# A change to a kernel

A Trainium2 kernel in raw Bass. Each change is traced through the code before it is run; then its result is given, and at the end why.

## The inputs

From the reference program:

~~~python
kernel_name = 'mk_gnn_ffn_d1_gnn_r32_f92a8b'
_drawn_inputs = setup_inputs
def setup_inputs(seed: int=0):
    np.random.seed(seed)
    _w = jnp.asarray
    def _rec_inputs():
        import jax
        import jax.numpy as jnp
        _gk = jax.random.key(seed)
        x = -0.0003019 + 1 * jax.random.normal(jax.random.fold_in(_gk, 1), (10000, 1024), jnp.float32)
        src = jax.random.randint(jax.random.fold_in(_gk, 2), (5000,), 0, 10000, jnp.int32)
        dst = jnp.minimum((10000 * jax.random.uniform(jax.random.fold_in(_gk, 3), (5000,)) ** 2.0).astype(jnp.int32), 9999)
        _o = jnp.argsort(dst, stable=True)
        src = src[_o]
        dst = dst[_o]
        return (x, src, dst)
    x, src, dst = _rec_inputs()
    def _L0_gnn_setup():
        import jax, jax.numpy as jnp
        import numpy as np
        N = 625
        E = 10000
        D_IN = 1024
        D_OUT = 1024
        key = jax.random.key(seed)
        k1, k2, k3, k4 = jax.random.split(key, 4)
        x = jax.random.normal(k1, (N, D_IN), dtype=jnp.float32)
        edge_index = jax.random.randint(k2, (2, E), 0, N, dtype=jnp.int64)
        W = jax.random.normal(k3, (D_OUT, D_IN), dtype=jnp.float32) * (1.0 / np.sqrt(D_IN))
        b = jax.random.normal(k4, (D_OUT,), dtype=jnp.float32) * 0.01
        return {'x': x, 'edge_index': edge_index, 'W': W, 'b': b}
    _L0_gnn_all = _L0_gnn_setup()
    _L0_gnn_in = {k: v for k, v in _L0_gnn_all.items() if k in ('W', 'b')}
    del _L0_gnn_all
    def _L0_ffn_setup():
        import jax, jax.numpy as jnp
        import numpy as np
        B, S, D = (8, 128, 1024)
        E, R, K = (6, 16, 2)
        key = jax.random.key(seed)
        ks = jax.random.split(key, 9)
        sc = 0.02
        return {'x': jax.random.normal(ks[0], (B, S, D), jnp.float32), 'base_W': jax.random.normal(ks[1], (D, D), jnp.float32) * sc, 'base_b': jax.random.normal(ks[2], (D,), jnp.float32) * sc, 'shared_A': jax.random.normal(ks[3], (R, D), jnp.float32) * sc, 'shared_B': jax.random.normal(ks[4], (D, R), jnp.float32) * sc, 'routed_A': jax.random.normal(ks[5], (E, R, D), jnp.float32) * sc, 'routed_B': jax.random.normal(ks[6], (E, D, R), jnp.float32) * sc, 'router_W': jax.random.normal(ks[7], (E, D), jnp.float32) * sc, 'router_b': jax.random.normal(ks[8], (E,), jnp.float32) * sc}
    _L0_ffn_all = _L0_ffn_setup()
    _L0_ffn_in = {k: v for k, v in _L0_ffn_all.items() if k in ('base_W', 'base_b', 'shared_A', 'shared_B', 'routed_A', 'routed_B', 'router_W', 'router_b')}
    del _L0_ffn_all
    return {'x': x, 'src': src, 'dst': dst, 'L0_gnn_W': _L0_gnn_in['W'], 'L0_gnn_b': _L0_gnn_in['b'], 'L0_ffn_base_W': _L0_ffn_in['base_W'], 'L0_ffn_base_b': _L0_ffn_in['base_b'], 'L0_ffn_shared_A': _L0_ffn_in['shared_A'], 'L0_ffn_shared_B': _L0_ffn_in['shared_B'], 'L0_ffn_routed_A': _L0_ffn_in['routed_A'], 'L0_ffn_routed_B': _L0_ffn_in['routed_B'], 'L0_ffn_router_W': _L0_ffn_in['router_W'], 'L0_ffn_router_b': _L0_ffn_in['router_b']}
def setup_inputs(seed=0):
    import zlib
    import numpy as np
    out = dict(_drawn_inputs(seed))
    spreads = {}
    factors = {'L0_gnn_b': 7.577,
     'L0_ffn_base_b': 4.218,
     'L0_ffn_router_W': 7.87,
     'L0_ffn_router_b': 200.0}
    for name, (base, spread) in spreads.items():
        noise = np.random.default_rng([zlib.crc32(name.encode()), seed]).standard_normal(out[name].shape)
        drawn = base * np.exp(spread * noise) if base else spread * noise
        out[name] = jnp.asarray(drawn.astype(out[name].dtype))
    for name, factor in factors.items():
        out[name] = (out[name] * factor).astype(out[name].dtype)
    return out
~~~

## The kernel

This version passes the check below. Parts that the changes do not touch are left out, as marked.

~~~python
from contextlib import ExitStack
import concourse.bass as bass
from concourse import mybir
F32 = mybir.dt.float32
F32R = mybir.dt.float32r
BF16 = mybir.dt.bfloat16
I32 = mybir.dt.int32
U32 = mybir.dt.uint32
ALU = mybir.AluOpType
ACT = mybir.ActivationFunctionType
AX = mybir.AxisListType
P = 128
N = 10000
D = 1024
E = 5000
TILES = -(-N // P)
NPAD = TILES * P
CHUNKS = -(-E // P)
EPAD = CHUNKS * P
KB = D // P
HALF = 512
EXPERTS, RANK, TOPK = 6, 16, 2
ROUTED = RANK
LOGITS = RANK * (EXPERTS + 1)
HCOLS = LOGITS + EXPERTS
KLOW = LOGITS + 1
LN_EPS = 1e-5
GATE_EPS = 1e-6
GROUP = HALF // TILES
GROUPS = -(-CHUNKS // GROUP)
SPILLW = D + 1
FAR = 20000
class Chain:
    def __init__(self, sem, per):
        self.sem, self.per, self.tile, self.at = sem, per, 0, 0
    def start(self, tile):
        self.tile, self.at = tile, 0
    def link(self, eng, ins):
        self.at += 1
        ins.then_inc(self.sem, 1)
        eng.wait_ge(self.sem, self.tile * self.per + self.at)
    def end(self):
        assert self.at == self.per, (self.at, self.per)
class Step:
    def __init__(self, k, q):
        self.k, self.q, self.i = k, q, 2 * k + q
    def has(self, a):
        return not isinstance(self.i, int) or 0 <= self.i + a < TILES
    def tile(self, a):
        return self.i + a
    def par(self, a):
        return (self.q + a) % 2
    def half(self, a):
        return self.k + (self.q + a) // 2
def pipeline(eng, body, first, last):
    a, b = 2, TILES - 2
    b -= (b - a) % 2
    for i in range(first, a):
        body(Step(i // 2, i % 2))
    with eng.Fori(a // 2, b // 2) as k:
        body(Step(k, 0))
        body(Step(k, 1))
    for i in range(b, last + 1):
        body(Step(i // 2, i % 2))
def gnn_ffn(nc, x, src, dst, w_t, b, base_t, a_t, b_low, router_b, out, deg_dram, spill_dram):
    with ExitStack() as ctx:
        def sem(name):
            return ctx.enter_context(nc.semaphore(name))
        def bank(name):
            return ctx.enter_context(nc.psum_tensor(name, [P, HALF], F32))
        base = -(-nc.sbuf_base // 64) * 64
        at = [base]
        size = {F32: 4, F32R: 4, I32: 4, U32: 4, BF16: 2}
        def place(name, shape, dt, offset=None):
            n = size[dt]
            for s in shape[1:]:
                n *= s
            here = at[0] if offset is None else offset
            if offset is None:
                at[0] += -(-n // 32) * 32
            return nc.alloc_sbuf_tensor_at(name, shape, dt, offset=here), here
        def sb(name, shape, dt, offset=None):
            return place(name, shape, dt, offset)[0]
        w_hi = sb("w_hi", [P, KB, D], F32R)
# ... lines 85 to 105 left out
        xg = sb("xg", [P, D], F32)
# ... lines 107 to 109 left out
        ident = sb("ident", [P, P], F32)
        iota = sb("iota", [P, P], F32)
        sel = sb("sel", [P, P], F32R)
        rb_rows = sb("rb_rows", [P, EXPERTS], F32)
        before = sb("before", [P, EXPERTS, EXPERTS], F32)
# ... lines 115 to 117 left out
        tick = sb("tick", [P, 1], F32)
        tick_pool = sb("tick_pool", [P, 1], F32)
        row_now = sb("row_now", [P, 1], U32)
        neg_half = sb("neg_half", [P, 4], F32)
        pin = sb("pin", [P, 4], F32)
        pw = sb("pw", [P, 4], F32)
        st = sb("st", [P, 4, 6], F32)
        mv = sb("mv", [P, 2, 2], F32)
        scale = sb("scale", [P, 2], F32)
        shift = sb("shift", [P, 2], F32)
        dis = [sb(f"dis{q}", [P, 1], F32) for q in range(2)]
        ds = sb("ds", [P, 1], F32)
        sty = sb("sty", [P, 2, 6], F32)
        mvy = sb("mvy", [P, 2], F32)
        piny = sb("piny", [P, 1], F32)
        rstdy = sb("rstdy", [P, 1], F32)
        lg = sb("lg", [P, EXPERTS], F32)
        lg_max = sb("lg_max", [P, 1], F32)
        ex = sb("ex", [P, EXPERTS], F32)
        ex_sum = sb("ex_sum", [P, 1], F32)
        gate = sb("gate", [P, EXPERTS], F32)
        above = sb("above", [P, EXPERTS, EXPERTS], F32)
        tied = sb("tied", [P, EXPERTS, EXPERTS], F32)
        place_of = sb("place_of", [P, EXPERTS], F32)
        wt = sb("wt", [P, EXPERTS], F32)
        wt_sum = sb("wt_sum", [P, 1], F32)
        hs = sb("hs", [P, KLOW], F32)
        hs_hi = sb("hs_hi", [KLOW, P], F32R)
        hs_lo = sb("hs_lo", [KLOW, P], F32R)
        spill_flag = sb("spill_flag", [1, 1], I32)
        print("SBUF left", nc.sbuf_usable_end - at[0], "shared", shared_end - shared_at)
        slab = at[0] - base
        at[0] = shared_at
        hot_tile = sb("hot_tile", [P, CHUNKS, TILES], BF16)
        hot_local, o = place("hot_local", [P, CHUNKS, P], BF16)
        hot_slot = sb("hot_slot", [P, CHUNKS, P], BF16, o)
        slot_vals, o = place("slot_vals", [P, CHUNKS, 3, TILES], BF16)
        carry = sb("carry", [TILES, CHUNKS, TILES], F32, o)
        prod = sb("prod", [P, GROUP, TILES], F32)
        slots = sb("slots", [P, 3, TILES], F32)
        iota_i = sb("iota_i", [P, P], I32)
        src_i = sb("src_i", [P, CHUNKS], I32)
        dst_i = sb("dst_i", [P, CHUNKS], I32)
        parts_i = sb("parts_i", [P, 4, CHUNKS], I32)
        parts = sb("parts", [P, 4, CHUNKS], F32)
        vals = sb("vals", [P, 3, CHUNKS], F32)
        pos = sb("pos", [P, CHUNKS], F32)
        pos_max = sb("pos_max", [P, 1], F32)
        ones = sb("ones", [P, CHUNKS], F32)
# ... lines 167 to 173 left out
        ctx.enter_context(nc.sbuf_tensor("slab", [P, slab // 4 + 16], F32))
        bt = [bank(f"bt{h}") for h in range(2)]
        bg = [bank(f"bg{h}") for h in range(2)]
        bo = [bank(f"bo{h}") for h in range(2)]
        bh = bank("bh")
        bm = bank("bm")
# ... lines 180 to 185 left out
        deg_stored, out_stored = sem("deg_stored"), sem("out_stored")
# ... lines 187 to 191 left out
        deg_ok, slots_hot_ok, slots_done = sem("deg_ok"), sem("slots_hot_ok"), sem("slots_done")
        max_ok, max_done, tables_ok = sem("max_ok"), sem("max_done"), sem("tables_ok")
        edge_chain = sem("edge_chain")
        row_copied, stats_ok, rstd_ok, scales_ok = (sem("row_copied"), sem("stats_ok"),
                                                    sem("rstd_ok"), sem("scales_ok"))
        g_ok, g_hi_ok, g_lo_ok, self_ok, self_full = (sem("g_ok"), sem("g_hi_ok"), sem("g_lo_ok"),
                                                      sem("self_ok"), sem("self_full"))
        sum_done, u_ok, ut_done, u_hi_ok, u_lo_ok = (sem("sum_done"), sem("u_ok"), sem("ut_done"),
                                                     sem("u_hi_ok"), sem("u_lo_ok"))
        prep_chain = sem("prep_chain")
        sum_chain = sem("sum_chain")
        first_done, y_ok, ystats_ok, rstdy_ok, z_ok = (sem("first_done"), sem("y_ok"),
                                                       sem("ystats_ok"), sem("rstdy_ok"),
                                                       sem("z_ok"))
        y_chain = sem("y_chain")
        zt_done, z_hi_ok, z_lo_ok, h_done, logits_ok, exp_ok = (
            sem("zt_done"), sem("z_hi_ok"), sem("z_lo_ok"), sem("h_done"), sem("logits_ok"),
            sem("exp_ok"))
        hs_ok, hst_done, hs_hi_ok, hs_lo_ok, second_done, out_ok = (
            sem("hs_ok"), sem("hst_done"), sem("hs_hi_ok"), sem("hs_lo_ok"), sem("second_done"),
            sem("out_ok"))
        route_chain, route_last, xb_ok = sem("route_chain"), sem("route_last"), sem("xb_ok")
        def rows(t):
            return bass.ds(t * P, P)
        block = ctx.enter_context(nc.Block())
        @block.sync
        def _(sp):
            sp.dma_start(src_i[:], src.rearrange("(p c) -> p c", c=CHUNKS)).then_inc(edges_in, 16)
            sp.dma_start(dst_i[:], dst.rearrange("(p c) -> p c", c=CHUNKS)).then_inc(edges_in, 16)
            for k in range(KB):
                sp.dma_start(w_raw[:, k, :], w_t[k * P:(k + 1) * P, :]).then_inc(w_in[k], 16)
            for q in range(2):
                sp.dma_start(xb[q][:], x[q * P:(q + 1) * P, :]).then_inc(x_in[q], 16)
            sp.dma_start(b_rows[:], b.partition_broadcast(P)).then_inc(rows_in, 16)
            sp.dma_start(rb_rows[:], router_b.partition_broadcast(P)).then_inc(rows_in, 16)
            for k in range(KB):
                sp.dma_start(base_raw[:, k, :], base_t[k * P:(k + 1) * P, :]) \
                    .then_inc(base_in[k], 16)
            sp.dma_start(a_raw[:], a_t.rearrange("(k p) n -> p k n", p=P)).then_inc(a_in, 16)
            sp.dma_start(bl_raw[:], b_low).then_inc(bl_in, 16)
            sp.wait_ge(deg_ok, 1)
            sp.dma_start(deg_dram.rearrange("(t p) a -> t (p a)", p=P), deg_t[:]) \
                .then_inc(deg_stored, 16)
            def step(s):
                if s.has(-2):
                    sp.wait_ge(out_ok, 2 * (s.tile(-2) + 1))
                    sp.dma_start(out[rows(s.tile(-2)), :], y[s.par(-2)][:]).then_inc(out_stored, 16)
                if s.has(2):
                    sp.wait_ge(y_ok, 2 * (s.tile(0) + 1))
                    sp.dma_start(xb[s.par(2)][:], x[rows(s.tile(2)), :]) \
                        .then_inc(x_in[s.par(2)], 16)
            pipeline(sp, step, 0, TILES + 1)
            sp.wait_ge(deg_stored, 16)
            sp.wait_ge(out_stored, 16 * TILES)
        @block.gpsimd
        def _(pool):
            nc.gpsimd.memset(ident[:], 0.0).then_inc(zeroed, 1)
            nc.gpsimd.memset(low_b[:], 1.0).then_inc(zeroed, 1)
            nc.gpsimd.memset(before[:], 1.0).then_inc(zeroed, 1)
            nc.gpsimd.iota(iota_i[:], pattern=[[1, P]], base=0, channel_multiplier=0) \
                .then_inc(consts, 1)
            pool.wait_ge(zeroed, 3)
            nc.gpsimd.affine_select(out=ident[:], in_=ident[:], compare_op=ALU.not_equal, fill=1.0,
                                    base=0, pattern=[[-1, P]], channel_multiplier=1) \
# ... lines 256 to 259 left out
            nc.gpsimd.affine_select(out=before[:], in_=before[:], compare_op=ALU.is_gt, fill=0.0,
                                    base=0, pattern=[[1, EXPERTS], [-1, EXPERTS]],
                                    channel_multiplier=0).then_inc(consts, 1)
            nc.gpsimd.memset(ones_b[:], 1.0).then_inc(consts, 1)
            nc.gpsimd.memset(tick_pool[:], 1.0)
            nc.gpsimd.memset(ones[:], 1.0).then_inc(consts, 1)
            nc.gpsimd.memset(neg_half[:], -0.5).then_inc(consts, 1)
            nc.gpsimd.memset(pin[:], 1.0).then_inc(consts, 1)
            nc.gpsimd.memset(hs[:], 1.0).then_inc(consts, 1)
            for k in range(KB):
                pool.wait_ge(w_in[k], 16)
                pool.wait_ge(w_hi_ok, k + 1)
                nc.gpsimd.tensor_tensor(w_lo[:, k, :], w_raw[:, k, :], w_hi[:, k, :].bitcast(F32),
                                        ALU.subtract).then_inc(w_lo_ok, 1)
            for k in range(KB):
                pool.wait_ge(base_in[k], 16)
                pool.wait_ge(rest_hi_ok, k + 1)
                nc.gpsimd.tensor_tensor(base_lo[:, k, :], base_raw[:, k, :],
                                        base_hi[:, k, :].bitcast(F32), ALU.subtract) \
                    .then_inc(rest_lo_ok, 1)
            pool.wait_ge(a_in, 16)
            pool.wait_ge(bl_in, 16)
            pool.wait_ge(rest_hi_ok, KB + 2)
            nc.gpsimd.tensor_tensor(a_lo[:], a_raw[:], a_hi[:].bitcast(F32), ALU.subtract) \
                .then_inc(rest_lo_ok, 1)
            nc.gpsimd.tensor_tensor(bl_lo[:], bl_raw[:], bl_hi[:].bitcast(F32), ALU.subtract) \
                .then_inc(rest_lo_ok, 1)
            def gather(t):
                nc.gpsimd.tensor_copy(row_now[:], slot_row[:, bass.ds(t, 1)]).then_inc(row_copied, 1)
                nc.gpsimd.tensor_copy(pin[:, 2:3], deg_col[:, bass.ds(t, 1)]) \
                    .then_inc(row_copied, 1)
                pool.wait_ge(row_copied, 2 * (t + 1))
                nc.gpsimd.tensor_tensor(tick_pool[:], tick_pool[:], tick_pool[:], ALU.mult)
                nc.gpsimd.indirect_dma_start(
                    xg[:], None, x, bass.IndirectOffsetOnAxis(ap=row_now[:, 0:1], axis=0),
                    bounds_check=N - 1, oob_is_err=False).then_inc(rows_gathered, 16)
                nc.gpsimd.indirect_dma_start(
                    pin[:, 3:4], None, deg_dram,
                    bass.IndirectOffsetOnAxis(ap=row_now[:, 0:1], axis=0),
                    bounds_check=N - 1, oob_is_err=False).then_inc(degs_gathered, 16)
            pool.wait_ge(tables_ok, 1)
            pool.wait_ge(deg_stored, 16)
            nc.gpsimd.memset(xg[:], 0.0).then_inc(consts, 1)
            pool.wait_ge(consts, 10)
            gather(0)
            def step(s):
                if s.has(1):
                    n = s.tile(1)
                    pool.wait_ge(degs_gathered, 16 * (n + 1))
                    pool.wait_ge(stats_ok, n + 1)
                    if not (isinstance(n, int) and n == 0):
                        pool.wait_ge(scales_ok, n)
                        pool.wait_ge(sum_done, n)
                    nc.gpsimd.tensor_tensor(pw[:], pin[:], neg_half[:], ALU.pow) \
                        .then_inc(rstd_ok, 1)
                    pool.wait_ge(self_ok, 2 * (n + 1))
                    pool.sem_inc(self_full, 1)
                if s.has(2):
                    f = s.tile(2)
                    pool.wait_ge(g_hi_ok, f)
                    pool.wait_ge(g_lo_ok, 2 * f)
                    pool.wait_ge(rstd_ok, f)
                    gather(f)
                if s.has(0):
                    c = s.tile(0)
                    pool.wait_ge(ystats_ok, c + 1)
                    nc.gpsimd.tensor_tensor(rstdy[:], piny[:], neg_half[:, 0:1], ALU.pow) \
                        .then_inc(rstdy_ok, 1)
            pipeline(pool, step, -1, TILES - 1)
        @block.scalar
        def _(act):
            for k in range(KB):
                act.wait_ge(w_in[k], 16)
                nc.scalar.activation(w_hi[:, k, :], w_raw[:, k, :], ACT.Copy).then_inc(w_hi_ok, 1)
            for k in range(KB):
# ... lines 335 to 341 left out
            def prepare(s):
                n = s.tile(1)
# ... lines 344 to 347 left out
                nc.scalar.activation(u[:, 0:D], xb[s.par(1)][:], ACT.Identity,
                                     bias=shift[:, 0:1], scale=scale[:, 0:1]).then_inc(self_ok, 1)
                nc.scalar.activation(u[:, D:D + 1], dis[s.par(1)][:], ACT.Copy) \
                    .then_inc(self_ok, 1)
                act.wait_ge(g_ok, n + 1)
                if not first:
                    act.wait_ge(sum_done, n)
                nc.scalar.activation(g_hi[:], xg[:], ACT.Copy).then_inc(g_hi_ok, 1)
            def step(s):
                if s.has(1):
                    prepare(s)
                if s.has(-1):
                    p = s.tile(-1)
# ... lines 361 to 370 left out
                if s.has(1):
                    n = s.tile(1)
# ... lines 373 to 379 left out
                if s.has(-1):
                    p = s.tile(-1)
                    act.wait_ge(hst_done, p + 1)
                    nc.scalar.activation(hs_hi[:], bm[0:KLOW, 0:P], ACT.Copy).then_inc(hs_hi_ok, 1)
            pipeline(act, step, -1, TILES)
        @block.tensor
        def _(pe):
            pe.wait_ge(hot_ok, 1)
            pe.wait_ge(consts, 9)
            for c in range(CHUNKS):
                last = nc.tensor.matmul(bo[0][0:TILES, c:c + 1], hot_tile[:, c, :], ones_b[:],
                                        start=True, stop=True)
            last.then_inc(counts_done, 1)
            pe.wait_ge(hot_ok, 2)
            for c in range(CHUNKS):
                nc.tensor.matmul(bh[0:TILES, 0:P], hot_tile[:, c, :], hot_local[:, c, :],
                                 start=(c == 0), stop=(c == CHUNKS - 1)).then_inc(deg_done, 1)
            for c in range(CHUNKS):
                nc.tensor.matmul(bm[:, 0:TILES], hot_local[:, c, :], hot_tile[:, c, :],
                                 start=(c == 0), stop=(c == CHUNKS - 1)).then_inc(deg_done, 1)
            pe.wait_ge(carry_ok, 1)
            banks = [bt[0], bt[1], bg[0], bg[1]]
            for g in range(GROUPS):
                c0, c1 = g * GROUP, min((g + 1) * GROUP, CHUNKS)
                if g >= len(banks):
                    pe.wait_ge(prefix_used, g - len(banks) + 1)
                ps = banks[g % len(banks)][:, 0:(c1 - c0) * TILES]
                nc.tensor.matmul(ps, low_b[:], hot_tile[:, c0:c1, :].rearrange("p c t -> p (c t)"),
                                 start=True, stop=False)
                pe.wait_ge(consts_cast, 2)
                nc.tensor.matmul(ps, ones_rows[:],
                                 carry[:, c0:c1, :].rearrange("p c t -> p (c t)"),
                                 start=False, stop=True).then_inc(prefix_done, 1)
            pe.wait_ge(slots_hot_ok, 1)
            for c in range(CHUNKS):
                last = nc.tensor.matmul(bo[1][:, 0:3 * TILES], hot_slot[:, c, :],
                                        slot_vals[:, c, :, :].rearrange("p v t -> p (v t)"),
                                        start=(c == 0), stop=(c == CHUNKS - 1))
            last.then_inc(slots_done, 1)
            pe.wait_ge(max_ok, 1)
            nc.tensor.transpose(bo[0][0:1, 0:P], pos_max[:], ident[:]).then_inc(max_done, 1)
            def product(ps, hi, lo, m_hi, m_lo, n, ends):
                for k in range(KB):
                    nc.tensor.matmul(ps, hi[:, k, :], m_hi[:, k, n], start=(k == 0), stop=False)
                    nc.tensor.matmul(ps, hi[:, k, :], m_lo[:, k, n], start=False, stop=False)
                    last = nc.tensor.matmul(ps, lo[:, k, :], m_hi[:, k, n], start=False,
                                            stop=(ends and k == KB - 1))
                return last
            def transposes(of, done):
                for h in range(2):
                    for k in range(4):
                        last = nc.tensor.transpose(bt[h][:, k * P:(k + 1) * P],
                                                   of[:, (4 * h + k) * P:(4 * h + k + 1) * P],
                                                   ident[:])
                    last.then_inc(done, 1)
            def step(s):
                if s.has(0):
                    c = s.tile(0)
                    pe.wait_ge(u_hi_ok, 2 * (c + 1))
                    pe.wait_ge(u_lo_ok, 2 * (c + 1))
                    if not s.has(-1):
                        pe.wait_ge(w_hi_ok, KB)
                        pe.wait_ge(w_lo_ok, KB)
                    else:
                        pe.wait_ge(y_ok, 2 * c)
                    product(bg[0][:], u_hi, u_lo, w_hi, w_lo, slice(0, HALF), True) \
                        .then_inc(first_done, 1)
                if s.has(-1):
                    p = s.tile(-1)
                    pe.wait_ge(z_ok, p + 1)
                    transposes(z, zt_done)
                if s.has(0):
                    product(bg[1][:], u_hi, u_lo, w_hi, w_lo, slice(HALF, D), True) \
                        .then_inc(first_done, 1)
                if s.has(-1):
                    p = s.tile(-1)
                    pe.wait_ge(z_hi_ok, 2 * (p + 1))
                    pe.wait_ge(z_lo_ok, 2 * (p + 1))
                    if not s.has(-2):
                        pe.wait_ge(rest_hi_ok, KB + 2)
                        pe.wait_ge(rest_lo_ok, KB + 2)
                    else:
                        pe.wait_ge(hs_ok, p)
                    product(bh[:, 0:HCOLS], z_hi, z_lo, a_hi, a_lo, slice(0, HCOLS), True) \
                        .then_inc(h_done, 1)
                if s.has(1):
                    n = s.tile(1)
                    pe.wait_ge(g_hi_ok, n + 1)
                    pe.wait_ge(g_lo_ok, 2 * (n + 1))
                    if s.has(-2):
                        pe.wait_ge(hs_lo_ok, s.tile(-1))
# ... lines 471 to 474 left out
                    nc.tensor.matmul(bm[:, HALF - 2:HALF - 1], sel[:].bitcast(F32), pw[:, 3:4],
                                     start=True, stop=True).then_inc(sum_done, 1)
                if s.has(-1):
                    if s.has(-2):
                        pe.wait_ge(out_ok, 2 * s.tile(-1))
                    product(bo[0][:], z_hi, z_lo, base_hi, base_lo, slice(0, HALF), False)
                if s.has(1):
                    pe.wait_ge(u_ok, s.tile(1) + 1)
                    transposes(u, ut_done)
                if s.has(-1):
                    p = s.tile(-1)
                    pe.wait_ge(hs_ok, p + 1)
                    nc.tensor.transpose(bm[0:KLOW, 0:P], hs[:], ident[:]).then_inc(hst_done, 1)
                    product(bo[1][:], z_hi, z_lo, base_hi, base_lo, slice(HALF, D), False)
                    pe.wait_ge(hs_hi_ok, p + 1)
                    pe.wait_ge(hs_lo_ok, p + 1)
                    for h in range(2):
                        half = slice(h * HALF, (h + 1) * HALF)
# ... lines 493 to 498 left out
        def _(dve):
            edge = Chain(edge_chain, 10 ** 6)
            edge.start(0)
            def link(ins):
                edge.link(dve, ins)
            dve.wait_ge(consts, 9)
            nc.vector.memset(ones_rows[:], 1.0).then_inc(consts_cast, 1)
            nc.vector.tensor_copy(iota[:], iota_i[:]).then_inc(consts_cast, 1)
            dve.wait_ge(edges_in, 32)
            for v, (of, op, by) in enumerate([(src_i, ALU.logical_shift_right, 7),
# ... lines 509 to 514 left out
            def hot(o, of, width):
                return nc.vector.tensor_tensor(
                    o, of.unsqueeze(2).to_broadcast([P, CHUNKS, width]),
                    iota[:, 0:width].unsqueeze(1).to_broadcast([P, CHUNKS, width]), ALU.is_equal)
            hot(hot_tile[:], parts[:, 0, :], TILES).then_inc(hot_ok, 1)
            hot(hot_local[:], parts[:, 1, :], P).then_inc(hot_ok, 1)
            dve.wait_ge(counts_done, 1)
            link(nc.vector.tensor_copy(counts[:], bo[0][0:TILES, 0:CHUNKS]))
# ... lines 523 to 536 left out
            for g in range(GROUPS):
# ... lines 538 to 540 left out
                ins = nc.vector.tensor_tensor(prod[:, 0:c1 - c0, :],
                                              ps.rearrange("p (c t) -> p c t", t=TILES),
                                              hot_tile[:, c0:c1, :], ALU.mult)
                ins.then_inc(prefix_used, 1)
                dve.wait_ge(prefix_used, g + 1)
                link(nc.vector.tensor_reduce(pos[:, c0:c1], prod[:, 0:c1 - c0, :], AX.X, ALU.add))
            nc.vector.tensor_reduce(pos_max[:], pos[:], AX.X, ALU.max).then_inc(max_ok, 1)
            link(nc.vector.tensor_scalar(vals[:, 0, :], parts[:, 2, :], 1.0, None, ALU.add))
            link(nc.vector.tensor_copy(vals[:, 1, :], parts[:, 3, :]))
            link(nc.vector.tensor_scalar(vals[:, 2, :], parts[:, 1, :], 1.0, None, ALU.add))
            for v in range(3):
                link(nc.vector.tensor_tensor(
                    slot_vals[:, :, v, :], hot_tile[:],
                    vals[:, v, :].unsqueeze(2).to_broadcast([P, CHUNKS, TILES]), ALU.mult))
            hot(hot_slot[:], pos[:], P).then_inc(slots_hot_ok, 1)
            dve.wait_ge(slots_done, 1)
            link(nc.vector.tensor_copy(slots[:], bo[1][:, 0:3 * TILES]
                                       .rearrange("p (v t) -> p v t", t=TILES)))
            link(nc.vector.scalar_tensor_tensor(slots[:, 0, :], slots[:, 0, :], float(P),
                                                slots[:, 1, :], ALU.mult, ALU.add))
            link(nc.vector.tensor_scalar(slots[:, 1, :], slots[:, 0, :], float(P), float(FAR),
                                         ALU.is_lt, ALU.mult))
            link(nc.vector.scalar_tensor_tensor(slot_row[:], slots[:, 0, :], -float(P),
                                                slots[:, 1, :], ALU.add, ALU.add))
            link(nc.vector.tensor_scalar(slot_node[:], slots[:, 2, :], -1.0, None, ALU.add))
            dve.wait_ge(max_done, 1)
            link(nc.vector.tensor_reduce(pos_max[0:1, :], bo[0][0:1, 0:P], AX.X, ALU.max))
            nc.vector.tensor_scalar(spill_flag[:], pos_max[0:1, :], float(P), None, ALU.is_ge) \
                .then_inc(tables_ok, 1)
            prep = Chain(prep_chain, 6)
            sums_c = Chain(sum_chain, 1)
            yc = Chain(y_chain, 3)
            route = Chain(route_chain, 12)
            def prepare(s):
                n = s.tile(1)
                prep.start(n)
                xt = xb[s.par(1)]
                dve.wait_ge(x_in[s.par(1)], 16 * (s.half(1) + 1))
                for h in range(2):
                    prep.link(dve, nc.vector.bn_stats(st[:, h, :], xt[:, h * HALF:(h + 1) * HALF]))
                dve.wait_ge(rows_gathered, 16 * (n + 1))
                for h in range(2):
                    prep.link(dve, nc.vector.bn_stats(st[:, 2 + h, :],
                                                      xg[:, h * HALF:(h + 1) * HALF]))
                nc.vector.memset(tick[:], 0.0)
                nc.vector.bn_aggr(mv[:, 0, :], st[:, 0:2, :].rearrange("p a b -> p (a b)"))
                prep.link(dve, nc.vector.bn_aggr(mv[:, 1, :],
                                                 st[:, 2:4, :].rearrange("p a b -> p (a b)")))
                nc.vector.tensor_scalar(pin[:, 0:2], mv[:, :, 1], LN_EPS, None, ALU.add) \
                    .then_inc(stats_ok, 1)
                dve.wait_ge(rstd_ok, n + 1)
                if s.has(0):
                    dve.wait_ge(self_ok, 2 * n)
                prep.link(dve, nc.vector.tensor_tensor(scale[:], pw[:, 0:2], pw[:, 2:4], ALU.mult))
                nc.vector.tensor_copy(dis[s.par(1)][:], pw[:, 2:3])
                nc.vector.scalar_tensor_tensor(shift[:], mv[:, :, 0], -1.0, scale[:], ALU.mult,
                                               ALU.mult).then_inc(scales_ok, 1)
                prep.end()
                dve.wait_ge(scales_ok, n + 1)
                nc.vector.tensor_scalar(xg[:], xg[:], scale[:, 1:2], shift[:, 1:2], ALU.mult,
                                        ALU.add).then_inc(g_ok, 1)
                if s.has(0):
                    dve.wait_ge(sum_done, n)
                nc.vector.tensor_scalar(sel[:], iota[:], slot_node[:, bass.ds(n, 1)], None,
                                        ALU.is_equal).then_inc(g_lo_ok, 1)
                dve.wait_ge(g_hi_ok, n + 1)
                nc.vector.tensor_tensor(g_lo[:], xg[:], g_hi[:].bitcast(F32), ALU.subtract) \
                    .then_inc(g_lo_ok, 1)
            def low_parts(s, a, hi, lo, hi_ok, lo_ok):
                for h in range(2):
                    dve.wait_ge(hi_ok, 2 * s.tile(a) + h + 1)
                    nc.vector.tensor_tensor(lo[:, 4 * h:4 * h + 4, :],
                                            bt[h][:].rearrange("p (k n) -> p k n", n=P),
                                            hi[:, 4 * h:4 * h + 4, :].bitcast(F32),
                                            ALU.subtract).then_inc(lo_ok, 1)
            def finish(s):
                t = s.tile(-2)
                for h in range(2):
                    half = slice(h * HALF, (h + 1) * HALF)
                    dve.wait_ge(second_done, 2 * t + h + 1)
                    yh = y[s.par(-2)][:, half]
                    nc.vector.tensor_tensor(yh, bo[h][:], yh, ALU.add).then_inc(out_ok, 1)
            def make_y(s):
                c = s.tile(0)
# ... lines 625 to 640 left out
            def make_z(s):
                c = s.tile(0)
                dve.wait_ge(rstdy_ok, c + 1)
                nc.vector.tensor_scalar(z[:], y[s.par(0)][:], mvy[:, 0:1], rstdy[:], ALU.subtract,
                                        ALU.mult).then_inc(z_ok, 1)
            def choose(s):
                p = s.tile(-1)
# ... lines 648 to 681 left out
            def add_sum(s):
                n = s.tile(1)
# ... lines 684 to 689 left out
                for h in range(2):
                    half = slice(h * HALF, (h + 1) * HALF)
                    ins = nc.vector.tensor_tensor(u[:, half], bt[h][:], u[:, half], ALU.add)
                ins.then_inc(u_ok, 1)
                nc.vector.scalar_tensor_tensor(xb[s.par(1)][:], b_rows[:], ds[:], xb[s.par(1)][:],
                                               ALU.mult, ALU.add).then_inc(xb_ok, 1)
                sums_c.end()
            def step(s):
# ... lines 698 to 703 left out
                if s.has(0):
                    dve.wait_ge(xb_ok, s.tile(0) + 1)
# ... lines 706 to 716 left out
                if s.has(-1):
                    p = s.tile(-1)
                    dve.wait_ge(hs_hi_ok, p + 1)
                    nc.vector.tensor_tensor(hs_lo[:], bm[0:KLOW, 0:P], hs_hi[:].bitcast(F32),
                                            ALU.subtract).then_inc(hs_lo_ok, 1)
            pipeline(dve, step, -1, TILES + 1)
def kernel(x, src, dst, L0_gnn_W, L0_gnn_b, L0_ffn_base_W, L0_ffn_base_b, L0_ffn_shared_A,
# ... lines 724 to 726 left out
    from concourse.bass_utils import run_bass_kernel_spmd
    def padded(a, n, fill):
        p = np.full((n,) + a.shape[1:], fill, a.dtype)
        p[:a.shape[0]] = a
        return p
# ... lines 732 to 748 left out
    aps = [nc.dram_tensor(n, v.shape, mybir.dt.from_np(v.dtype), kind="ExternalInput").ap()
           for n, v in arrays.items()]
    out = nc.dram_tensor("out", (NPAD, D), F32, kind="ExternalOutput").ap()
    deg = nc.dram_tensor("deg", (NPAD, 1), F32).ap()
    spill = nc.dram_tensor("spill", (NPAD + P, SPILLW), F32).ap()
# ... lines 754 to 757 left out
~~~

## The check

Each version is built for the chip and then run in the instruction-level simulator with its race detector on. The run must end, and the outputs must be finite and agree with the reference within bounds. A version can fail by a data race, a semaphore race, a deadlock, NaN or inf, wrong values, a read of memory that it has not written, or a refusal by the build. The simulator fills memory that was never written with NaN and refuses most reads of bytes that still belong to an earlier tile.

## Change 1, to the kernel above

~~~diff
--- before.py
+++ after.py
@@ -145,6 +145,14 @@
         hs_hi = sb("hs_hi", [KLOW, P], F32R)
         hs_lo = sb("hs_lo", [KLOW, P], F32R)
         spill_flag = sb("spill_flag", [1, 1], I32)
+        spill_row = sb("spill_row", [P, CHUNKS], U32)
+        spill_key = sb("spill_key", [P, CHUNKS], F32)
+        key_now = sb("key_now", [P, 1], F32)
+        lane = sb("lane", [P, 1], F32)
+        lane_i = sb("lane_i", [P, 1], I32)
+        earlier = sb("earlier", [P, 1], F32)
+        target = sb("target", [P, 1], U32)
+        spill_diag, spill_ones, same, spill_low = (y[0][:, v * P:(v + 1) * P] for v in range(4))
         print("SBUF left", nc.sbuf_usable_end - at[0], "shared", shared_end - shared_at)
         slab = at[0] - base
         at[0] = shared_at
@@ -211,6 +219,17 @@
             sem("hs_ok"), sem("hst_done"), sem("hs_hi_ok"), sem("hs_lo_ok"), sem("second_done"),
             sem("out_ok"))
         route_chain, route_last, xb_ok = sem("route_chain"), sem("route_last"), sem("xb_ok")
+        spill_low_ok, spill_keys_ok, spill_zeroed = (sem("spill_low_ok"), sem("spill_keys_ok"),
+                                                     sem("spill_zeroed"))
+        spill_zero_ok, spill_copied, spill_in, spill_deg_in = (
+            sem("spill_zero_ok"), sem("spill_copied"), sem("spill_in"), sem("spill_deg_in"))
+        spill_var_ok, spill_pow_ok, spill_v_ok, spill_diag_ok = (
+            sem("spill_var_ok"), sem("spill_pow_ok"), sem("spill_v_ok"), sem("spill_diag_ok"))
+        spill_keys_done, spill_same_ok, spill_sum_done, spill_sum_ok = (
+            sem("spill_keys_done"), sem("spill_same_ok"), sem("spill_sum_done"),
+            sem("spill_sum_ok"))
+        spill_added, spill_chain, spill_back, spill_pick = (
+            sem("spill_added"), sem("spill_chain"), sem("spill_back"), sem("spill_pick"))
         def rows(t):
             return bass.ds(t * P, P)
         block = ctx.enter_context(nc.Block())
@@ -299,6 +318,47 @@
                     bounds_check=N - 1, oob_is_err=False).then_inc(degs_gathered, 16)
             pool.wait_ge(tables_ok, 1)
             pool.wait_ge(deg_stored, 16)
+            spills = pool.value_load(spill_flag[0:1, 0:1], min_val=0, max_val=1)
+            with pool.If(spills > 0):
+                nc.gpsimd.iota(lane_i[:], pattern=[[0, 1]], base=0, channel_multiplier=1) \
+                    .then_inc(spill_low_ok, 1)
+                nc.gpsimd.memset(spill_low, 1.0).then_inc(spill_low_ok, 1)
+                pool.wait_ge(spill_low_ok, 2)
+                nc.gpsimd.affine_select(out=spill_low, in_=spill_low, compare_op=ALU.is_gt,
+                                        fill=0.0, base=0, pattern=[[-1, P]],
+                                        channel_multiplier=1).then_inc(spill_low_ok, 1)
+                nc.gpsimd.memset(spill_ones, 1.0).then_inc(spill_low_ok, 1)
+                pool.wait_ge(spill_keys_ok, 1)
+                nc.gpsimd.memset(u[:], 0.0).then_inc(spill_zeroed, 1)
+                nc.gpsimd.memset(xg[:], 0.0).then_inc(spill_zeroed, 1)
+                pool.wait_ge(spill_zeroed, 2)
+                with pool.Fori(0, TILES + 1) as t:
+                    pool.dma_start(spill_dram[rows(t), :], u[:]).then_inc(spill_zero_ok, 16)
+                pool.wait_ge(spill_zero_ok, 16 * (TILES + 1))
+                pool.wait_ge(deg_stored, 16)
+                with pool.Fori(0, CHUNKS) as c:
+                    nc.gpsimd.tensor_copy(row_now[:], spill_row[:, bass.ds(c, 1)]) \
+                        .then_inc(spill_copied, 1)
+                    pool.wait_ge(spill_copied, c + 1)
+                    nc.gpsimd.tensor_tensor(tick_pool[:], tick_pool[:], tick_pool[:], ALU.mult)
+                    nc.gpsimd.indirect_dma_start(
+                        xg[:], None, x, bass.IndirectOffsetOnAxis(ap=row_now[:, 0:1], axis=0),
+                        bounds_check=N - 1, oob_is_err=False).then_inc(spill_in, 16)
+                    nc.gpsimd.indirect_dma_start(
+                        pin[:, 3:4], None, deg_dram,
+                        bass.IndirectOffsetOnAxis(ap=row_now[:, 0:1], axis=0),
+                        bounds_check=N - 1, oob_is_err=False).then_inc(spill_deg_in, 16)
+                    pool.wait_ge(spill_deg_in, 16 * (c + 1))
+                    pool.wait_ge(spill_var_ok, c + 1)
+                    nc.gpsimd.tensor_tensor(pw[:], pin[:], neg_half[:], ALU.pow) \
+                        .then_inc(spill_pow_ok, 1)
+                    pool.wait_ge(spill_sum_ok, 2 * (c + 1))
+                    nc.gpsimd.tensor_tensor(tick_pool[:], tick_pool[:], tick_pool[:], ALU.mult)
+                    nc.gpsimd.indirect_dma_start(
+                        spill_dram, bass.IndirectOffsetOnAxis(ap=target[:, 0:1], axis=0), u[:],
+                        None, bounds_check=NPAD + P - 1, oob_is_err=True, compute_op=ALU.add) \
+                        .then_inc(spill_added, 16)
+                    pool.wait_ge(spill_added, 16 * (c + 1))
             nc.gpsimd.memset(xg[:], 0.0).then_inc(consts, 1)
             pool.wait_ge(consts, 10)
             gather(0)
@@ -313,6 +373,11 @@
                     nc.gpsimd.tensor_tensor(pw[:], pin[:], neg_half[:], ALU.pow) \
                         .then_inc(rstd_ok, 1)
                     pool.wait_ge(self_ok, 2 * (n + 1))
+                    nc.gpsimd.tensor_tensor(tick_pool[:], tick_pool[:], tick_pool[:], ALU.mult)
+                    with pool.If(spills > 0):
+                        pool.dma_start(u[:], spill_dram[rows(n), :], accum_op=ALU.add) \
+                            .then_inc(spill_back, 16)
+                        pool.wait_ge(spill_back, 16 * (n + 1))
                     pool.sem_inc(self_full, 1)
                 if s.has(2):
                     f = s.tile(2)
@@ -418,6 +483,21 @@
             last.then_inc(slots_done, 1)
             pe.wait_ge(max_ok, 1)
             nc.tensor.transpose(bo[0][0:1, 0:P], pos_max[:], ident[:]).then_inc(max_done, 1)
+            pe.wait_ge(tables_ok, 1)
+            spills = pe.value_load(spill_flag[0:1, 0:1], min_val=0, max_val=1)
+            with pe.If(spills > 0):
+                pe.wait_ge(spill_low_ok, 4)
+                with pe.Fori(0, CHUNKS) as c:
+                    pe.wait_ge(spill_diag_ok, c + 1)
+                    nc.tensor.matmul(bm[:, 0:P], spill_ones, spill_diag, start=True, stop=True) \
+                        .then_inc(spill_keys_done, 1)
+                    pe.wait_ge(spill_v_ok, c + 1)
+                    pe.wait_ge(spill_same_ok, c + 1)
+                    for h in range(2):
+                        nc.tensor.matmul(bt[h][:], same, u[:, h * HALF:(h + 1) * HALF],
+                                         start=True, stop=True)
+                    nc.tensor.matmul(bh[:, 0:1], same, u[:, D:D + 1], start=True, stop=True) \
+                        .then_inc(spill_sum_done, 1)
             def product(ps, hi, lo, m_hi, m_lo, n, ends):
                 for k in range(KB):
                     nc.tensor.matmul(ps, hi[:, k, :], m_hi[:, k, n], start=(k == 0), stop=False)
@@ -567,6 +647,72 @@
             link(nc.vector.tensor_reduce(pos_max[0:1, :], bo[0][0:1, 0:P], AX.X, ALU.max))
             nc.vector.tensor_scalar(spill_flag[:], pos_max[0:1, :], float(P), None, ALU.is_ge) \
                 .then_inc(tables_ok, 1)
+            dve.wait_ge(tables_ok, 1)
+            spills = dve.value_load(spill_flag[0:1, 0:1], min_val=0, max_val=1)
+            with dve.If(spills > 0):
+                spill = Chain(spill_chain, 6)
+                link(nc.vector.scalar_tensor_tensor(parts[:, 1, :], parts[:, 0, :], float(P),
+                                                    parts[:, 1, :], ALU.mult, ALU.add))
+                link(nc.vector.scalar_tensor_tensor(parts[:, 3, :], parts[:, 2, :], float(P),
+                                                    parts[:, 3, :], ALU.mult, ALU.add))
+                link(nc.vector.tensor_scalar(pos[:], pos[:], float(P), None, ALU.is_ge))
+                dve.wait_ge(spill_low_ok, 4)
+                link(nc.vector.tensor_copy(lane[:], lane_i[:]))
+                link(nc.vector.tensor_scalar(parts[:, 1, :], parts[:, 1, :], lane[:], 1.0, ALU.add,
+                                             ALU.add))
+                link(nc.vector.tensor_tensor(parts[:, 1, :], parts[:, 1, :], pos[:], ALU.mult))
+                link(nc.vector.tensor_scalar(spill_key[:], parts[:, 1, :], lane[:], 1.0,
+                                             ALU.subtract, ALU.subtract))
+                link(nc.vector.scalar_tensor_tensor(parts[:, 3, :], parts[:, 3, :], -float(FAR),
+                                                    pos[:], ALU.add, ALU.mult))
+                nc.vector.tensor_scalar(spill_row[:], parts[:, 3, :], float(FAR), None, ALU.add) \
+                    .then_inc(spill_keys_ok, 1)
+                with dve.Fori(0, CHUNKS) as c:
+                    spill.start(c)
+                    spill.link(dve, nc.vector.tensor_copy(key_now[:], spill_key[:, bass.ds(c, 1)]))
+                    nc.vector.tensor_scalar(spill_diag, ident[:], key_now[:], None, ALU.mult) \
+                        .then_inc(spill_diag_ok, 1)
+                    dve.wait_ge(spill_in, 16 * (c + 1))
+                    for h in range(2):
+                        ins = nc.vector.bn_stats(st[:, h, :], xg[:, h * HALF:(h + 1) * HALF])
+                    spill.link(dve, ins)
+                    nc.vector.memset(tick[:], 0.0)
+                    spill.link(dve, nc.vector.bn_aggr(
+                        mv[:, 1, :], st[:, 0:2, :].rearrange("p a b -> p (a b)")))
+                    nc.vector.tensor_scalar(pin[:, 1:2], mv[:, 1, 1:2], LN_EPS, None, ALU.add) \
+                        .then_inc(spill_var_ok, 1)
+                    dve.wait_ge(spill_pow_ok, c + 1)
+                    spill.link(dve, nc.vector.tensor_tensor(scale[:, 1:2], pw[:, 1:2], pw[:, 3:4],
+                                                            ALU.mult))
+                    nc.vector.tensor_scalar(u[:, 0:D], xg[:], mv[:, 1, 0:1], scale[:, 1:2],
+                                            ALU.subtract, ALU.mult)
+                    nc.vector.tensor_copy(u[:, D:D + 1], pw[:, 3:4]).then_inc(spill_v_ok, 1)
+                    dve.wait_ge(spill_keys_done, c + 1)
+                    nc.vector.tensor_scalar(same, bm[:, 0:P], key_now[:], None, ALU.is_equal) \
+                        .then_inc(spill_same_ok, 1)
+                    dve.wait_ge(spill_same_ok, c + 1)
+                    spill.link(dve, nc.vector.tensor_tensor(spill_diag, same, spill_low, ALU.mult))
+                    spill.link(dve, nc.vector.tensor_reduce(earlier[:], spill_diag, AX.X, ALU.add))
+                    spill.end()
+                    pick = Chain(spill_pick, 5)
+                    pick.start(c)
+                    pick.link(dve, nc.vector.tensor_scalar(earlier[:], earlier[:], 0.5, None,
+                                                           ALU.is_lt))
+                    pick.link(dve, nc.vector.scalar_tensor_tensor(
+                        earlier[:], key_now[:], 0.0, earlier[:], ALU.is_ge, ALU.mult))
+                    pick.link(dve, nc.vector.tensor_scalar(key_now[:], key_now[:], lane[:],
+                                                           float(NPAD), ALU.subtract,
+                                                           ALU.subtract))
+                    pick.link(dve, nc.vector.tensor_tensor(key_now[:], key_now[:], earlier[:],
+                                                           ALU.mult))
+                    nc.vector.tensor_scalar(target[:], key_now[:], lane[:], float(NPAD), ALU.add,
+                                            ALU.add).then_inc(spill_sum_ok, 1)
+                    dve.wait_ge(spill_sum_done, c + 1)
+                    for h in range(2):
+                        nc.vector.tensor_copy(u[:, h * HALF:(h + 1) * HALF], bt[h][:])
+                    pick.link(dve, nc.vector.tensor_copy(u[:, D:D + 1], bh[:, 0:1]))
+                    pick.end()
+                    nc.vector.memset(tick[:], 0.0).then_inc(spill_sum_ok, 1)
             prep = Chain(prep_chain, 6)
             sums_c = Chain(sum_chain, 1)
             yc = Chain(y_chain, 3)
~~~

### Trace

1. The hunks in order.
- H1: new SBUF tensors `spill_row`, `spill_key`, `key_now`, `lane`, `lane_i`, `earlier`, `target`; four [128,128] views of `y[0]`: `spill_diag`, `spill_ones`, `same`, `spill_low`.
- H2: nineteen new semaphores.
- H3: GpSimd loads `spill_flag`; under `If(spills > 0)` it zeroes `spill_dram`, gathers per chunk and scatter-adds `u`.
- H4: the GpSimd step gains a `tick_pool` multiply and a conditional accumulating DMA into `u` before `self_full`.
- H5: TensorE waits on `tables_ok`, loads the flag, and runs conditional matmuls into `bm`, `bt`, `bh`.
- H6: VectorE loads the flag and runs a conditional block with chains `spill` (6) and `pick` (5).

2. Is the branch taken? TILES = 79, CHUNKS = 40, EPAD = 5120, NPAD = 10112.
- The operators (`logical_shift_right, 7`) and the use of `vals` matter here. `slot_row` is built from `parts[:, 2]` and `parts[:, 3]` and indexes the gather of `x`. `slot_node` is built from `parts[:, 1]` and selects the receiving node. `hot_tile` comes from `parts[:, 0]`.
- The only printed entry of the list is index 0: `enumerate([(src_i, ALU.logical_shift_right, 7),`. If v = 0 writes `parts[:, 0]`, the tiles are grouped by `src`. The other entries and the loop body are left out.
- Grouped by `src` (uniform): 5000/78.1 ≈ 64 edges per tile with deviation 8, so 128 is eight deviations away. The 120 padded edges matter only if the fill value lies in a real tile, and the padding call is left out.
- Grouped by `dst`: tile 0 would get 5000·sqrt(128/10000) ≈ 566 edges, and `hot(hot_slot[:], pos[:], P)` would drop all with position 128 or more. The earlier version has no spill path and agrees with the reference, which rules out such a loss.
- The same argument covers padding only partly: padded edges could overflow harmlessly in a tile of padded nodes. 120 edges in tile 78 plus about 8 real ones is near 128. With a fill such as FAR the tile index is 156, `hot_tile` is zero and `pos` is 0. The fill is not visible.
- Most likely `spill_flag` = 0 and all `If` bodies are skipped. They are still built, and step 7 traces them for the other case.

3. Are the three `value_load`s ordered after the write? `spill_flag` is written by the instruction carrying `.then_inc(tables_ok, 1)`. GpSimd has `pool.wait_ge(tables_ok, 1)`; TensorE and VectorE each gain the same wait. The semaphore has one increment. The flag is I32 [1,1], written as 0 or 1. The Trainium skill does not say which sequencers may load a value from SBUF.

4. Can the new TensorE wait deadlock? `tables_ok` needs `max_done`, which the transpose before the wait supplies, and `slots_done`, issued earlier still. No cycle forms.

5. The unconditional multiply in H4. It reads and writes `tick_pool`, as does the multiply in `gather`. Is a same-engine read-after-write left without a wait?
- After `gather(0)`: step −1 (n = 0) waits `degs_gathered >= 16`, then `stats_ok`, then `self_ok >= 2`, then multiplies. No semaphore is attached to either multiply. The indirect DMA follows the multiply in the Pool queue, and its completion is waited on. `self_ok` descends from `rstd_ok`, incremented by the `pow`, a later Pool instruction.
- Next, `gather(1)` in the same step: two copies increment `row_copied`, then `pool.wait_ge(row_copied, 4)`, then the multiply. The copies are issued after the H4 multiply.
- The Trainium skill's "GPSIMD Engine Reference" gives an in-order queue per core and warns only for partitions written by a different core. Here each core touches its own 16 partitions of `tick_pool`, and the copies, which span all 128 partitions, complete after the earlier multiply on every core. The wait on `row_copied` closes it. The same holds for n = 40 (`row_copied >= 84`) and n = 78, where no gather follows.

6. Does `pool.sem_inc(self_full, 1)` still mean the same? With the branch skipped it follows `pool.wait_ge(self_ok, 2 * (n + 1))` as before, once per n from 0 to 78. The count stays 79.

7. The bodies, if taken.
- `link` counts: nine... counted exactly, the `link` calls inside the `If` are eight. They raise `edge_chain` only there, and no `link` is printed after the block, so skipping leaves no unmet wait.
- `spill.link`: key copy, stats, aggregate, scale, diag, reduce = 6. `pick.link`: four plus the last copy = 5. Both asserts hold.
- `spill_low_ok`: GpSimd waits at 2 before issuing more; the others wait for the full 4.
- `spill_sum_ok`: 2 per trip; GpSimd waits for 2, 4, … 80. The copies into `u` complete under the fifth `pick` link before the second increment.
- `u` and `xg` across trips: VectorE's write in trip c+1 follows `spill_in`, issued after `spill_added >= 16(c+1)`. Closed.
- `spill_diag` is rewritten after `spill_keys_done`; `bm` is rewritten after `spill_diag_ok`, which follows the read. `same` is rewritten in trip c+1 after `spill_sum_done` of trip c.
- `target`: first occurrences of a key take the key, all others NPAD + lane, at most 10239 = `NPAD + P - 1`. The indices are unique, as the Trainium skill's "DMA: Bandwidth & Descriptors" requires for a scatter.
- `pw` reads `pin` (memset 1.0) and `pin[:, 1:2]`, ordered by `spill_var_ok`.
- First trip: `bh` and `bm` were last read for the degrees, under `deg_ok`, ahead of `tables_ok` on VectorE's queue; those lines are left out.
- Weak spot: `u`, `y[0]` and `xg` may lie in the shared region; ScalarE has no spill wait. The placements are left out.

8. Legality at build.
- Matmuls use `y` views and `u`. Both are read by VectorE without a bitcast and `u` is transposed with an F32 identity, so both operands are float32. Outputs are 128, 512 and 1 columns, each within a bank.
- VectorE instructions take at most one PSUM input. GpSimd touches no PSUM. Accumulating DMAs come from GpSimd, the permitted queue.
- `u[:]` is used up to column D, and `spill_dram` rows are `SPILLW` = 1025 wide; the declared width of `u` is left out.
- Space: 160 + 160 + 5·32 = 480 bytes per partition; the total cannot be formed.
- Semaphores: about 48 are printed, plus the left-out ones and arrays (`w_in`, `base_in` 8 each), roughly 85; with 19 more about 105, under the 256 of the Trainium skill's "Trainium Architecture — The Big Picture".
- `with pool.If` sits inside `Fori` in the pipeline, using a register loaded before; nothing printed forbids or confirms it.

9. Weighing. No fault is certain in the printed lines. `spill_flag` and `spill_dram` already exist for this path, the chain counts match, and the flag is most likely 0. The remaining risks are a build refusal (registers, dynamic DMA, space) and a race report on `tick_pool`. The riskiest executed access is the H4 multiply next to the one in `gather`, closed by `pool.wait_ge(row_copied, 2 * (t + 1))`. The version is expected to pass.

Verdict before the run: it passes the check (chance of passing: 77 in 100).

### Result

The version passed the check.

## Why change 1 passed

A near version failed with a data race:

~~~text
RaceCondition: Single-core race (core 0)
READ(spill_flag_113) without proper synchronization with prior op WRITE(spill_flag_113) which is DVE instruction #44, but this READ is only synchronized with DVE instructions through #43.
Prior Instruction I-2352 : DVE TensorScalarPtr wait:S[edge_chain]>=27 out=[dt.int32@spill_flag_113_set:[[1, 1], [1, 1]]] in=[dt.float32@pos_max_135_set:[[1, 1], [1, 1]], 128] op0=AluOpType.is_ge reverse0=False op1=AluOpType.bypass reverse1=False apply_transpose=False is_tensor_scalar_addr=False is_scalar_tensor_tensor=False is_tensor_tensor_scan=False negate_second_output=False  update:S[tables_ok]++1
[cut]
~~~

From that version to this one:

~~~diff
--- before.py
+++ after.py
@@ -648,4 +648,5 @@
             nc.vector.tensor_scalar(spill_flag[:], pos_max[0:1, :], float(P), None, ALU.is_ge) \
                 .then_inc(tables_ok, 1)
+            dve.wait_ge(tables_ok, 1)
             spills = dve.value_load(spill_flag[0:1, 0:1], min_val=0, max_val=1)
             with dve.If(spills > 0):
~~~

The easiest place to break was the new read of `spill_flag` on VectorE. The flag is written by `nc.vector.tensor_scalar(spill_flag[:], ...)`, which carries `.then_inc(tables_ok, 1)`, and `dve.value_load(spill_flag[0:1, 0:1], ...)` follows it in the same queue. The rule comes from the message: queue order does not count for such a read, which needs a wait that covers the write or an explicit drain. The line `dve.wait_ge(tables_ok, 1)` supplies the wait. `tables_ok` has one printed increment, so only that write can meet the wait.

The near version lacks this line. Its message names the writer as I-2352, "DVE instruction #44", with `update:S[tables_ok]++1`, and says the read is synchronized only "through #43". The last wait before the read is then the `link` on the `pos_max` reduction, one instruction earlier. The reader's part of the message is cut; the diff leaves the VectorE load as the only printed read of the flag without a wait, since GpSimd and TensorE keep their waits on `tables_ok`.

The Trainium skill's "PSUM — Partial Sum Buffer" agrees: a sequencer instruction waits only until earlier instructions are dispatched, not completed. A stale flag could send VectorE down a different branch from GpSimd and TensorE (not run). The earlier kernel needed no such wait, because no printed line read the flag.

On a chip. No chip run of this version is shown, and a pass in the simulator leaves that open.

The trace in hindsight. Step 3 decided it by finding the wait on `tables_ok` before each of the three loads, the line the near version lacked.

Step 8 counts slightly high in "about 48 are printed": the earlier kernel prints 46 `sem(...)` names.

Step 2 rested on left-out lines (the `parts` list, the padding fill); the result does not show whether the branch was taken. Step 7's placement doubt and step 8's width of `u` and semaphore total also rested on left-out lines. The result settles the build doubts (space, semaphores, `pool.If` inside `Fori`) and shows no race report on `tick_pool`. Step 9 ranked that multiply as the riskiest access; the near failure lay in the flag read.

To carry over. When a raw Bass change adds a `value_load` of a value that a compute instruction writes to SBUF, check that every loading engine first has a wait that covers the write, the writing engine included (there an explicit drain serves too).
